# A change to a kernel

A Trainium2 kernel in Tile. Each change is traced through the code before it is run; then its result is given, and at the end why.

## The inputs

From the reference program:

~~~python
kernel_name = 'mk_gnn_ffn_d4_gnn_r32_202eb6'
~~~

The reference program's inputs, by name, type and shape:

~~~text
x: float32 [3125, 256]
src: int32 [50000]
dst: int32 [50000]
L0_gnn_W: float32 [256, 256]
L0_gnn_att_src: float32 [4, 64]
L0_gnn_att_dst: float32 [4, 64]
L0_gnn_bias: float32 [256]
L0_ffn_router_w: float32 [8, 256]
L0_ffn_w1: float32 [8, 256, 256]
L0_ffn_b1: float32 [8, 256]
L0_ffn_w2: float32 [8, 256, 256]
L0_ffn_b2: float32 [8, 256]
L1_gnn_W1: float32 [256, 256]
L1_gnn_a1_src: float32 [4, 64]
L1_gnn_a1_dst: float32 [4, 64]
L1_gnn_W2: float32 [256, 256]
L1_gnn_a2_src: float32 [1, 256]
L1_gnn_a2_dst: float32 [1, 256]
L1_ffn_U_i: float32 [256, 256]
L1_ffn_V_i: float32 [256, 256]
L1_ffn_b_i: float32 [256]
L1_ffn_U_f: float32 [256, 256]
L1_ffn_V_f: float32 [256, 256]
L1_ffn_b_f: float32 [256]
L1_ffn_U_c: float32 [256, 256]
L1_ffn_V_c: float32 [256, 256]
L1_ffn_b_c: float32 [256]
L1_ffn_U_o: float32 [256, 256]
L1_ffn_V_o: float32 [256, 256]
L1_ffn_b_o: float32 [256]
L2_gnn_W1: float32 [256, 256]
L2_gnn_b1: float32 [256]
L2_gnn_W2: float32 [256, 256]
L2_gnn_b2: float32 [256]
L2_gnn_W3: float32 [256, 256]
L2_gnn_b3: float32 [256]
L2_ffn_Wr: float32 [256, 8]
L2_ffn_br: float32 [8]
L2_ffn_ln_g: float32 [8, 256]
L2_ffn_ln_b: float32 [8, 256]
L2_ffn_W1: float32 [8, 256, 1024]
L2_ffn_b1: float32 [8, 1024]
L2_ffn_W2: float32 [8, 1024, 256]
L2_ffn_b2: float32 [8, 256]
L3_gnn_W: float32 [256, 256]
L3_ffn_Wg: float32 [256, 8]
L3_ffn_bg: float32 [8]
L3_ffn_W1: float32 [8, 256, 512]
L3_ffn_b1: float32 [8, 512]
L3_ffn_W2: float32 [8, 512, 256]
L3_ffn_b2: float32 [8, 256]
~~~

## The kernel

This version passes the check below. Parts that the changes do not touch are left out, as marked.

~~~python
from contextlib import ExitStack, nullcontext
import concourse.bass as bass
import concourse.tile as tile
from concourse import mybir
from concourse.ap import dram_disjoint_views
from concourse._compat import with_exitstack
from concourse.masks import make_identity
F32 = mybir.dt.float32
I32 = mybir.dt.int32
BF16 = mybir.dt.bfloat16
FP16 = mybir.dt.float16
AF = mybir.ActivationFunctionType
ALU = mybir.AluOpType
AX = mybir.AxisListType
PSUM = bass.MemoryType.PSUM
DRAM = bass.MemoryType.DRAM
P = 128
N = 3125
NT = 25
NP = NT * P
LAST = N - (NT - 1) * P
D = 256
KD = D // P
NH, HC = 4, 64
E = 8
EP, ET = 125, 400
DUMP = NP * NP
GRP = 5
WIN, HALF = 16, 100
# ... lines 30 to 32 left out
GROUP, MANY = 32, 5
QUAD = P // GROUP
APART = 9
FIRST, SECOND, THIRD = 9, 12, 17
GROUPED = (NT - APART) * QUAD
# ... lines 38 to 40 left out
PAIR = 2
# ... lines 42 to 54 left out
EPS = 1e-5
# ... lines 56 to 59 left out
def even_spans(width, tiles=NT):
    count = -(-tiles // width)
    cuts = [-(-tiles * i // count) for i in range(count + 1)]
    return [(a, b - a) for a, b in zip(cuts, cuts[1:])]
class Net:
    def __init__(self, ctx, tc, w, out):
        self.tc, self.nc, self.w, self.out = tc, tc.nc, w, out
        nc = tc.nc
        const = ctx.enter_context(tc.tile_pool(name="const", bufs=1))
        dram = ctx.enter_context(tc.tile_pool(name="dram", bufs=1, space=DRAM))
# ... lines 70 to 74 left out
        self.expo = const.tile([P, NT], F32, name="expo")
# ... lines 76 to 86 left out
        self.after = const.tile([P, P], F32, name="after")
# ... lines 88 to 108 left out
        self.turned = dram.tile([GROUPED, MANY * P], BF16, name="turned")
# ... lines 110 to 134 left out
        first = counted("first", [P, E], [[EACH, E]], 0, 0)
        counted("place", [P, 1], [[0, 1]], 0, 1)
        rows = counted("rows2", [P, NT, 1], [[2 * P, NT], [0, 1]], 0, 2)
# ... lines 138 to 163 left out
    def pool(self, ctx, name, bufs, **kw):
        if "space" not in kw:
            kw["reuse_waits"] = "tile"
        return ctx.enter_context(self.tc.tile_pool(name=name, bufs=bufs, **kw))
    def load(self, pool, name, shape, rearrange=None, **kw):
        t = pool.tile(shape, F32, name=name)
        src = self.w[name]
        self.nc.sync.dma_start(t, src.rearrange(rearrange, **kw) if rearrange else src)
        return t
# ... lines 173 to 182 left out
        for t0 in range(0, NT - 1, 6):
# ... lines 184 to 196 left out
    def results_by_tile(self, ctx, each=3, ahead=4):
# ... lines 198 to 200 left out
        def load(t0):
            n = min(each, NT - t0)
            got = pool.tile([P, each, 2, D], F32, name="got")
            full = min(n, NT - 1 - t0)
            if full:
                nc.sync.dma_start(
                    got[:, :full],
                    self.results[2 * t0 * P : 2 * (t0 + full) * P, :].rearrange(
                        "(t p r) d -> p t r d", p=P, r=2
                    ),
                )
            if t0 + n == NT:
                nc.sync.dma_start(
                    got[:LAST, n - 1],
                    self.results[2 * (NT - 1) * P : 2 * N, :].rearrange("(p r) d -> p r d", r=2),
                )
            loaded.append(got)
        def add(t):
            while len(loaded) * each < min(t + each * ahead - each + 1, NT):
                load(len(loaded) * each)
# ... lines 221 to 228 left out
        for t0 in range(0, each * ahead, each):
            load(t0)
        return add
    def store_sums(self, t):
        self.nc.scalar.dma_start(self.sums[t * P : (t + 1) * P, :], self.x[:, t, :])
    def load_sums(self):
        for t0, n in spans(3):
            self.nc.sync.dma_start(
                self.x[:, t0 : t0 + n, :],
# ... lines 238 to 273 stand in the diff
            dst, src[:, t, :], mean, rstd, op0=ALU.subtract, op1=ALU.mult
        )
    def normed_by_scalar(self, dst, src, stats, t):
        mean, rstd, less = stats(t)
        self.nc.scalar.activation(dst, src[:, t, :], AF.Identity, scale=rstd, bias=less)
    def inverse_root(self, pool, to, var):
        nc, shape = self.nc, list(to.shape)
        sum_, half, square = [pool.tile(shape, F32, name=f"root{i}") for i in range(3)]
        nc.vector.tensor_scalar(sum_, var, EPS, None, op0=ALU.add)
        nc.vector.tensor_scalar(half, sum_, -0.5, None, op0=ALU.mult)
        nc.vector.tensor_scalar(
            to.bitcast(I32), sum_.bitcast(I32), -0.5, float(0x5F3759DF), op0=ALU.mult, op1=ALU.add
        )
        for i in range(3):
            nc.vector.tensor_mul(square, to, to)
            nc.vector.tensor_mul(square, square, half)
            nc.vector.scalar_tensor_tensor(to, square, 1.5, to, op0=ALU.add, op1=ALU.mult)
    def transposed(self, psum, dst, src):
        nc = self.nc
        pt = psum.tile([P, KD, P], F32, name="tp", padded_shape=[P, 512 // P, P])
        for k in range(KD):
            made = nc.tensor.transpose(pt[:, k, :], src[:, k * P : (k + 1) * P], self.ident)
        nc.scalar.copy(dst, pt)
        return made.ins
    def in_line(self, turn, use, ahead=2):
        for t in range(NT + ahead):
            if t < NT:
                ins = turn(t)
            if t >= ahead:
                with self.tc.issue_after(ins):
                    use(t - ahead)
    def product(self, ps, xt, wt):
        for k in range(KD):
            self.nc.tensor.matmul(ps, xt[:, k, :], wt[:, k, :], start=(k == 0), stop=(k == KD - 1))
    def edges_by_window(self, ctx, c, keep):
        nc = self.nc
        psum = self.pool(ctx, "tabps", 2, space=PSUM)
# ... lines 311 to 320 left out
        def number(name, pattern, rows=P, to=None, channel=0):
# ... lines 322 to 351 left out
        row = c.tile([HALF, 3], I32, name="row")
        first = c.tile([HALF, 3], F32, name="first")
# ... lines 354 to 365 left out
        for m, cut in ((HALF, slice(0, 2)), (GROUPED, slice(2, 3))):
# ... lines 367 to 370 left out
        nc.vector.tensor_scalar(first, first, 0.0, None, op0=ALU.max)
        nc.vector.tensor_copy(row, first)
        nc.vector.tensor_scalar(row, row, RUN.bit_length() - 1, None, op0=ALU.logical_shift_right)
        rows = c.tile([HALF, 3, MANY], I32, name="rows")
# ... lines 375 to 423 left out
        for of, to in ((source, self.from_), (rel, self.within)):
# ... lines 425 to 436 left out
        part = c.tile(sides, I32, name="part")
# ... lines 438 to 464 left out
        turned = []
# ... lines 466 to 537 left out
        for t0, n in spans(4):
# ... lines 539 to 553 left out
        few, two, some = 8, 2, 4
        block, end = 2 * P // WIN, NT * P // WIN
        now = {}
# ... lines 557 to 618 left out
            before = c.tile([P, P], F32, name="before")
# ... lines 620 to 656 left out
                    first = wk.tile([EP, block], F32, name="first")
# ... lines 658 to 672 left out
        psum = self.pool(ctx, "degpsum", 1, space=PSUM)
# ... lines 674 to 689 left out
        for t0 in range(0, ET, eight):
# ... lines 691 to 705 left out
    def table_columns(self, pool, t0, n, width, loops, few=GRP):
# ... lines 707 to 739 left out
    def attention_weights(self, pool, name, att, nh):
# ... lines 741 to 748 left out
        for i, a in enumerate(att):
            row = self.load_row(pool, a, D).rearrange("p (h c) -> p h c", h=nh)
# ... lines 751 to 787 left out
        for t0, n in spans(5):
# ... lines 789 to 807 left out
    def sweep(self, ctx, name, nh, psum, hv, target, begin, step, finish, apart):
# ... lines 809 to 815 left out
        chunks = even_spans(wide, apart.start)
        steps = 0
        q, rest = target_rows(*chunks[0]), apart.rest
        for i, (t0, n) in enumerate(chunks):
# ... lines 820 to 822 left out
            for s in range(NT):
                v = []
                for h in range(nh):
# ... lines 826 to 828 left out
                    nc.vector.scalar_tensor_tensor(
                        to, q[:, h, :w], hv[:, s, h, D // nh + 1 : D // nh + 2], cols[s],
                        op0=ALU.max, op1=ALU.mult,
                    )
                    v.append(to)
                step(acc, s, v)
                steps += n
                apart.upto(apart.share + (1 - apart.share) * steps / (apart.start * NT))
                for _ in range(apart.pace):
                    if rest and s > 0:
                        rest.pop(0)()
                if s == NT - 6 and i + 1 < len(chunks):
                    following = target_rows(*chunks[i + 1])
            rest += finish(t0, n, acc)
            q = following
        apart.upto(2)
        while rest:
            rest.pop(0)()
    def missed(self, pool, psum, name, den, need, flag):
        nc = self.nc
        nh = den.shape[-1]
        low = pool.tile([P, NT, nh], F32, name=name + "low")
        nc.vector.tensor_scalar(low, den, TINY, None, op0=ALU.is_gt)
        nc.vector.tensor_scalar(low, low, -1.0, 1.0, op0=ALU.mult, op1=ALU.add)
        nc.vector.tensor_mul(low, low, need.unsqueeze(2).to_broadcast([P, NT, nh]))
# ... lines 854 to 857 left out
        nc.vector.tensor_copy(self.flags[:, flag : flag + 1], pc[:1, :1])
    def attend4(self, ctx, name, psum, hv, target, loops, need, flag, done, rows, times,
                ready=None, ahead=None):
# ... lines 861 to 864 left out
        small, source = hv[:, :, :, HC], hv[:, :, :, HC + 1]
# ... lines 866 to 873 left out
        def step(acc, s, v):
            first, last, w = s == 0, s == NT - 1, v[0].shape[-1]
            made = None
            for h in (1, 0, 3, 2):
                r = h % 2 * HC
                with self.tc.issue_after(made) if made else nullcontext():
                    made = nc.tensor.matmul(
                        acc[h // 2][r : r + HC, :w], hv[:, s, h, :HC], v[h],
                        start=first, stop=last, tile_position=(0, r),
                    ).ins
# ... lines 884 to 906 left out
        def finish_apart(t, acc):
            inv = two.tile([P, 1, nh], F32, name="inv1")
            inverse(inv, acc[:, :, HC].unsqueeze(1), t, 1)
            pieces = numbers(t, acc[:, :, :HC], inv[:, 0, :])
            first = t - (t - apart.start) % PAIR
            if ready and (t == NT - 1 or t - first == PAIR - 1):
                apart.rest += ready(psum, first, t - first + 1)
            return pieces
        apart = GatheredAttention(self, ctx, name, psum, rows, target, times, finish_apart)
        if ahead:
            ahead(apart)
        accp = self.pool(ctx, name + "acc", 1, space=PSUM)
        def finish(t0, n, acc):
# ... lines 920 to 936 left out
            pieces = [sums]
            for j in range(n):
                more = []
                pieces.append(lambda j=j, more=more: more.extend(rows(j)))
                pieces += [lambda i=i, more=more: more[i]() if i < len(more) else None
                           for i in range(2)] if not loops else []
            for j in range(0, n if ready else 0, PAIR):
                pieces += ready(psum, t0 + j, min(PAIR, n - j))
# ... lines 945 to 951 stand in the diff
        accp = self.pool(ctx, name + "acc", 5, space=PSUM)
        target = self.prepare(one, psum, name, 1, hv, rows)
        dens = one.tile([P, NT, 1], F32, name=name + "dens")
        def begin(n):
            return [accp.tile([P, 512], F32, name="acc") for j in range(n)]
        def step(acc, s, v):
            for j, a in enumerate(acc):
                nc.tensor.matmul(
                    a[:, : D + 1], v[0][:, j * P : (j + 1) * P], hv[:, s, 0, : D + 1],
                    start=(s == 0), stop=(s == NT - 1),
                )
        def end(t, acc):
            den = dens[:, t, :]
            nc.vector.tensor_copy(den, acc[:, D : D + 1])
            inv = two.tile([P, 1], F32, name="inv")
# ... lines 967 to 977 stand in the diff
        self.sweep(ctx, name, 1, psum, hv, target, begin, step, finish, apart)
        self.missed(two, psum, name, dens, need, flag)
    def gnn0(self, experts):
        nc, x = self.nc, self.x
        with ExitStack() as ctx:
            c = self.pool(ctx, "g0const", 1)
            wk = self.pool(ctx, "g0work", 2)
            hv = c.tile([P, NT, NH, HC + 2], F32, name="g0hv")
# ... lines 986 to 988 left out
            with ExitStack() as edges_too, ExitStack() as early:
                with self.tc.using_default_side("right"):
# ... lines 991 to 993 left out
                wt = self.attention_weights(
                    pc, "L0_gnn_W", [f"L0_gnn_att_{side}" for side in ("src", "dst")], NH
# ... lines 996 to 999 left out
                psum = self.pool(early, "g0projps", 4, space=PSUM)
                z = pc.tile([P, ROW], F32, name="z")
                nc.vector.memset(z, 0.0)
                nc.sync.dma_start(self.results[2 * NP : 2 * NP + P, :], z[:, :D])
                nc.sync.dma_start(self.slots[0:P, :], z)
                stats = self.norm_stats(pc, x)
                xts = {}
                def turn(t):
                    xn = pw.tile([P, D], F32, name="xn")
                    self.normed(xn, x, stats, t)
                    xts[t] = pw.tile([P, KD, P], F32, name="xt")
                    xts["normed"] = nc.vector.scalar_tensor_tensor(
                        x[:, t, :], x[:, t, :], -1.0, xn, op0=ALU.add, op1=ALU.add
                    ).ins
                    return self.transposed(psum, xts[t], xn)
                self.in_line(turn, lambda t: self.values(psum, xts[t], wt, hv, t))
                self.edges_by_column(work, keep, xts["normed"], *edges)
                target = self.prepare(prep, psum, "g0a", NH, hv, self.scored[0])
                early.close()
                experts.begin(ctx)
                self.first_attention(experts, wk, hv, target, bias, keep, edges_too, loads)
    def first_attention(self, experts, wk, hv, target, bias, keep, edges, loads):
        nc, x = self.nc, self.x
        def done(t, num, inv):
            rows = wk.tile([P, NH, HC], F32, name="rows")
# ... lines 1025 to 1035 left out
        with ExitStack() as inner:
            psum = self.pool(inner, "g0aps", 3, space=PSUM)
            def ahead(apart):
                with ExitStack() as ctx, self.tc.using_default_side("right"):
                    windows = self.table(ctx, keep, psum)
                    for i, window in enumerate(windows):
                        window()
                        apart.share = 0.55 * (i + 1) / len(windows)
                        apart.upto(apart.share)
                        if apart.rest:
                            apart.rest.pop(0)()
                edges.close()
                for load in loads:
                    load()
            self.attend4(
                inner, "g0a", psum, hv, target, True, self.real, 1, done, self.scored[0],
# ... lines 1052 to 1058 stand in the diff
            need = c.tile([P, NT], F32, name="need")
            nc.vector.tensor_scalar(need, self.deg, 1.0, None, op0=ALU.is_gt)
            hv2 = c.tile([P, NT, 1, D + 2], F32, name="g1bhv")
            wt2 = self.attention_weights(
                c, "L1_gnn_W2", [f"L1_gnn_a2_{side}" for side in ("src", "dst")], 1
            )
            with ExitStack() as first:
# ... lines 1066 to 1068 left out
                with ExitStack() as inner, self.tc.using_default_side("right"):
                    pc = self.pool(inner, "g1proj", 1)
                    pw = self.pool(inner, "g1projwork", 4)
                    psum = self.pool(inner, "g1projps", 6, space=PSUM)
                    results = self.results_by_tile(inner)
                    wt = self.attention_weights(
                        pc, "L1_gnn_W1", [f"L1_gnn_a1_{side}" for side in ("src", "dst")], NH
                    )
                    stats = self.norm_stats(pc, x, ready=results)
                    xts = {}
                    def turn(t):
                        xn = pw.tile([P, D], F32, name="xn")
                        self.normed_by_scalar(xn, x, stats, t)
                        xts[t] = pw.tile([P, KD, P], F32, name="xt")
                        return self.transposed(psum, xts[t], xn)
                    self.in_line(turn, lambda t: self.values(psum, xts[t], wt, hv1, t))
                psum = self.pool(first, "g1aps", 3, space=PSUM)
                def between(t, num, inv):
                    rows = wk.tile([P, NH, HC], F32, name="rows")
# ... lines 1088 to 1091 left out
                    xt = wk.tile([P, KD, P], F32, name="ht")
                    return [
                        lambda: self.transposed(psum, xt, rows.rearrange("p h c -> p (h c)")),
                        lambda: self.values(psum, xt, wt2, hv2, t),
                    ]
                target = self.prepare(c1, psum, "g1a", NH, hv1, self.scored[1])
                self.attend4(
                    first, "g1a", psum, hv1, target, False, need, 2, between, self.scored[1],
                    (SECOND, 25.1, 16.0, 355.0, 1),
                )
            def done(t, num, inv):
                nc.vector.scalar_tensor_tensor(
                    x[:, t, :], num, inv, x[:, t, :], op0=ALU.mult, op1=ALU.add
# ... lines 1105 to 1114 stand in the diff
        self.product(ph[:, :D], xt, wt)
        vals = hv[:, t, :, 0:HC]
        nc.scalar.copy(vals, ph[:, :D].rearrange("p (h c) -> p h c", c=HC))
        a_src, a_src02, a_dst = scores
        for a, to in ((att[0], a_src), (att[1], a_dst)):
# ... lines 1120 to 1126 left out
    def attend(self, ctx, name, nh, loops, hv, scores, done):
# ... lines 1128 to 1134 left out
        accp = self.pool(ctx, name + "acc", 1, space=PSUM)
        psum = self.pool(ctx, name + "ps", 3, space=PSUM)
        for t0, n in spans(wide):
# ... lines 1138 to 1214 left out
                rows = two.tile([P, NH, HC], F32, name="rows")
# ... lines 1216 to 1219 left out
    def layer_tiles(self, pool, name, nh):
        hv = pool.tile([P, NT, NH, HC + 1], F32, name=name + "hv")
# ... lines 1222 to 1224 left out
    def gnn0_general(self):
        nc, x = self.nc, self.x
        with ExitStack() as ctx:
            c = self.pool(ctx, "gen_g0const", 1)
            wk = self.pool(ctx, "gen_g0work", 2)
            hv, scores = self.layer_tiles(c, "gen_g0", NH)
            bias = self.load_row(c, "L0_gnn_bias", D)
            with ExitStack() as inner:
# ... lines 1233 to 1237 left out
                stats = self.norm_stats(pc, x)
                for t in range(NT):
                    xn = pw.tile([P, D], F32, name="xn")
                    self.normed(xn, x, stats, t)
                    xt = pw.tile([P, KD, P], F32, name="xt")
# ... lines 1243 to 1274 left out
                        xn = pw.tile([P, D], F32, name="xn")
                        self.normed(xn, x, stats, t)
                        xt = pw.tile([P, KD, P], F32, name="xt")
# ... lines 1278 to 1294 left out
        for t0, n in even_spans(wide):
# ... lines 1296 to 1307 left out
    def convolve_rows(self, cpool, accp, loops, hs, done, ready, loads):
        nc = self.nc
        wide = 2
        step, waiting = 0, []
        for t0, n in spans(wide):
# ... lines 1313 to 1327 left out
            for s in range(NT):
# ... lines 1329 to 1334 left out
                while waiting and waiting[0][0] <= step:
                    waiting.pop(0)[1]()
            for t in range(n):
                done(t0 + t, [acc[t][:, i * D : (i + 1) * D] for i in range(len(hs.shape) - 2)])
            for lag, piece in ready(t0, n):
                waiting.append((step + lag, piece))
            waiting.sort(key=lambda entry: entry[0])
        return [piece for _, piece in loads + waiting]
    def gcn(self, name, weights, biases, loops, experts, split=True):
        nc, x = self.nc, self.x
        with ExitStack() as ctx:
            held = ctx.enter_context(ExitStack())
# ... lines 1347 to 1361 left out
            bs = [self.load(c, b, [P, KD]) for b in biases[:-1]]
# ... lines 1363 to 1373 left out
            stats = self.norm_stats(c, x)
# ... lines 1375 to 1381 left out
            def turn(t):
                xn = wk.tile([P, D], F32, name="xn")
                self.normed_by_scalar(xn, x, stats, t)
                xts[t] = wk.tile([P, KD, P], F32, name="xt")
                return self.transposed(psum, xts[t], xn)
# ... lines 1387 to 1398 left out
            for i in range(len(weights) - 1):
# ... lines 1400 to 1404 left out
                def done(t0, n, acc, i=i, after=after, next_layer=next_layer):
                    w = n * P
                    agg = aggs.tile([P, KD, 4 * P], F32, name="agg")
                    for f in range(KD):
                        a = agg[:, f, :w]
                        nc.vector.tensor_mul(a, acc[f][:, :w], dis[:, t0 * P : t0 * P + w])
                        nc.scalar.activation(a, a, AF.Relu, bias=bs[i][:, f : f + 1])
# ... lines 1412 to 1420 left out
                self.convolve(cpool, accp, loops, hs, done)
# ... lines 1422 to 1425 left out
            loads = [(10 + i * 360 // len(loads), load) for i, load in enumerate(loads)]
# ... lines 1427 to 1436 left out
            def ready(t0, n):
                pieces = experts.front(psum, t0, n)
                if t0 + n == NT - 1:
                    lags = [1] + [16 + j for j in range(n)] + [20, 23, 25]
                else:
                    lags = [2] + [34 + 4 * j for j in range(n)] + [46, 58, 70]
                lags += lags[-1:] * (len(pieces) - len(lags))
                if t0 + n == CERTAIN:
                    lags[-1] += 32
                return zip(lags, pieces)
# ... lines 1447 to 1453 stand in the diff
        W = NG * J
        G, L = GROUPS, CHUNK
# ... lines 1456 to 1475 stand in the diff
            moved = c.tile([P, 2, G, J], F32, name="moved")
            start_t = c.tile([P, 2, KD, R], F32, name="startt")
            def quarters(pz, stationary, moving, start, stop):
                for q in range(Q):
                    s = stationary[q] if isinstance(stationary, list) else stationary
                    m = moving if len(moving.shape) == 2 else moving[:, q, :]
                    made = nc.tensor.matmul(
                        pz[q * R : (q + 1) * R, :], s, m,
                        start=start, stop=stop, tile_position=(0, q * R),
# ... lines 1485 to 1499 stand in the diff
                        pz = psz.tile([P, W], F32, name="px", padded_shape=[P, 512])
                        for k in range(KD):
                            quarters(pz, steps[:, k, g, s, :], us[:, k], k == 0, k == KD - 1)
                        nc.vector.tensor_add(pre[:, g, s, :], pz, bs)
            with ExitStack() as inner:
# ... lines 1505 to 1511 stand in the diff
                nc.vector.memset(hist[:, :, L - 1], 0.0)
                def before_h(g, s):
                    pz = psum[g].tile([P, W], F32, name="pz", padded_shape=[P, 512])
                    made = nc.tensor.matmul(
                        pz, self.ident, pre[:, g, s, :], start=True, stop=False
                    )
                    return pz, made.ins
                def round_(begin=0):
                    first = wk.tile([P, 2, J], F32, name="first")
                    celt = wk.tile([P, KD, R], F32, name="celt")
                    nc.vector.tensor_copy(start_t[:, 0, :, 1:], hist[:, 1, L - 1, :, 0 : R - 1])
                    nc.vector.transpose(celt.rearrange("p k r -> p (k r)"), ends[:, 1, 1, :])
                    nc.vector.tensor_copy(start_t[:, 1, :, 1:], celt[:, :, 0 : R - 1])
# ... lines 1525 to 1532 left out
                    def carried(g):
                        to = wk.tile([P, J], F32, name=f"hc{g}")
# ... lines 1535 to 1537 left out
                    for g in range(G):
                        tile, last = before_h(g, begin)
                        pz.append(tile)
                    for s in range(begin, L):
                        for g in range(G):
                            with self.tc.issue_after(last):
                                for k in range(KD):
                                    made = quarters(
                                        pz[g], ht[g][:, k, :], vs[:, k], False, k == KD - 1
# ... lines 1547 to 1559 left out
                            now = wk.tile([P, J], F32, name=f"cell{g}")
                            made = nc.vector.scalar_tensor_tensor(
# ... lines 1562 to 1586 left out
                for b in range(0, R, R // 2):
                    cut = slice(b, b + R // 2)
# ... lines 1589 to 1619 left out
class GatheredAttention:
    def __init__(self, net, ctx, name, psum, rows, target, times, done):
        self.net, self.rows, self.done, self.psum = net, rows, done, psum
# ... lines 1623 to 1645 left out
        self.rest, self.share = [], 0
        self.got, self.columns, self.waiting = [], {}, []
        for t in range(self.start, NT):
            now, state = delay + (t - self.start) * each, {}
            for j in range(MANY):
                self.waiting.append(
                    (now + (j + 1) / MANY * each,
                     lambda t=t, j=j, state=state: self.some(t, j, state))
                )
            self.waiting.append((now + each + 6.0, lambda t=t, state=state: self.end(t, state)))
        self.waiting.sort(key=lambda entry: entry[0])
        self.fetch(AHEAD)
    def fetch(self, upto):
        nc, nh = self.net.nc, self.nh
        for n in range(len(self.got), min(upto, (NT - self.start) * MANY)):
            t, j = self.start + n // MANY, n % MANY
            if j == 0:
                to = self.columns[t] = self.work.tile([P, MANY * P], BF16, name="columns")
                w = (t - APART) * QUAD
                nc.sync.dma_start(
                    to,
                    self.net.turned[w : w + QUAD, :].unsqueeze(1).to_broadcast(
# ... lines 1668 to 1671 left out
            for g in range(QUAD):
                index = self.net.from_[:, (t - APART) * QUAD + g, j : j + 1]
                nc.gpsimd.indirect_dma_start(
                    out=tile[:, g, :], out_offset=None, in_=self.rows,
                    in_offset=bass.IndirectOffsetOnAxis(ap=index, axis=0),
                )
            self.got.append(tile)
    def upto(self, share):
        self.now = share * self.whole
        while self.waiting and self.waiting[0][0] <= self.now:
            self.waiting.pop(0)[1]()
    def begin(self, t, state):
        net, nc, nh, work = self.net, self.net.nc, self.nh, self.work
        four = [P, QUAD * MANY, GROUP]
        hot = state["hot"] = work.tile(four, F32, name="hot")
        w = (t - APART) * QUAD
        within = net.within[:, w : w + QUAD, :].rearrange("p g j -> p (g j)")
        nc.vector.tensor_tensor(
            hot, within.unsqueeze(2).to_broadcast(four),
            net.places.unsqueeze(1).to_broadcast(four), op=ALU.is_equal,
        )
        columns = self.columns.pop(t)
        nc.vector.tensor_scalar(columns, columns, net.within32, None, op0=ALU.is_equal)
# ... lines 1695 to 1702 left out
        factor = state["factor"] = work.tile([P, MANY, QUAD, nh], F32, name="factor")
        nc.vector.tensor_reduce(
            factor.rearrange("p j g h -> p (j g) h"),
# ... lines 1706 to 1709 left out
    def some(self, t, j, state):
# ... lines 1711 to 1714 left out
        rows = self.got[n].rearrange("p g (h c) -> p g h c", h=nh)
        factor = state["factor"][:, j]
        nc.vector.tensor_max(factor, factor, rows[:, :, :, width + 1])
        if j % 2:
            for g in range(QUAD):
                for h in range(nh):
                    part = rows[:, g, h, : width + 1]
                    nc.scalar.mul(part, part, factor[:, g, h : h + 1])
        else:
            part = rows[:, :, :, : width + 1]
# ... lines 1725 to 1728 left out
        made = None
        for g in reversed(range(QUAD)):
            with self.net.tc.issue_after(made) if made else nullcontext():
                made = nc.tensor.matmul(
# ... lines 1733 to 1738 left out
    def end(self, t, state):
        nh = self.nh
        acc = state["acc"][:, : D + 2 * nh].rearrange("p (h c) -> p h c", h=nh)
        for i, piece in enumerate(self.done(t, acc)):
            self.waiting.append((self.now + 4.0 * (i + 1), piece))
        self.waiting.sort(key=lambda entry: entry[0])
class Experts:
    def __init__(self, net, ctx, name, hid, router, w1, b1, w2, b2, bias=None, gain=None,
                 shift=None, keep_tokens=False, weighted=True, store=False, early=0, ahead=0,
                 more=0):
        self.net, self.nc, self.tc, self.name, self.hid = net, net.nc, net.tc, name, hid
# ... lines 1750 to 1753 left out
        self.ctx = ctx
# ... lines 1755 to 1768 left out
        self.upto = c.tile([P, E], F32, name="upto")
# ... lines 1770 to 1782 left out
        self.wk = self.net.pool(ctx, self.name + "front", 2)
# ... lines 1784 to 1804 left out
    def normalized(self, src, dsts):
        nc, n = self.nc, len(src)
        mv = self.wk.tile([P, PAIR, 2], F32, name="mv")
        for j, x in enumerate(src):
            st = self.wk.tile([P, 6], F32, name="bnst")
            nc.vector.bn_stats(st, x)
            nc.vector.bn_aggr(mv[:, j, :], st)
        rstd = self.wk.tile([P, PAIR], F32, name="rstd")
# ... lines 1813 to 1818 left out
        nc, net, x = self.nc, self.net, self.net.x
        few = PAIR
        ts = slice(t0, t0 + n)
        src = [x[:, t, :] for t in range(t0, t0 + n)]
# ... lines 1823 to 1826 left out
            rows = got["rows"] = self.sends.tile([P, few, ROW], F32, name="rows")
# ... lines 1828 to 1830 left out
                plain = got["plain"] = self.big.tile([P, few, D], F32, name="plain")
# ... lines 1832 to 1838 left out
        def turn(j):
            net.transposed(bank(), got["xnt"][:, j], got["tokens"][j])
            if self.keep:
                nc.vector.tensor_add(src[j], src[j], got["tokens"][j])
# ... lines 1843 to 1887 left out
            nc.vector.tensor_copy(got["rows"][:, :n, D + 1 : D + 2], slots[:, :, 1:])
# ... lines 1889 to 1957 left out
        pieces = [norm] + [lambda j=j: turn(j) for j in range(n)] + [route, place]
# ... lines 1959 to 2090 left out
        nc.vector.tensor_scalar(start, start, float(P), None, op0=ALU.mult)
# ... lines 2092 to 2118 left out
        cuts = []
# ... lines 2120 to 2155 left out
    def load(self, i):
        nc, net, hid = self.nc, self.net, self.hid
        rows = self.slot_rows.tile([P, 2, ROW], F32, name="slots")
        for j in range(self.size(i)):
            at = nc.values_load(
                self.regs[0:1, i, 2 + j : 3 + j], SP_ONLY, min_val=0, max_val=E * EACH - P,
                skip_runtime_bounds_check_because="clamped on the chip",
            )
            nc.sync.dma_start(rows[:, j, :], net.slots[bass.ds(at, P), :])
        e = nc.values_load(
            self.regs[0:1, i, 0:1], SP_ONLY, min_val=0, max_val=E - 1,
            skip_runtime_bounds_check_because="clamped on the chip",
        )
        first = self.firsts.tile([P, self.first_part.shape[-1]], F32, name="first")
        nc.sync.dma_start(
            first, self.first_part[bass.ds(e, 1), :, :].rearrange("e p c -> (e p) c")
        )
        self.state[i] = {
            "rows": rows, "w1": first[:, : 2 * hid], "par": first[:, 2 * hid : -D],
            "shift": first[:, -D:],
        }
    def run(self, planned=False, rest=()):
        nc, net, tc, x = self.nc, self.net, self.tc, self.net.x
        hid = self.hid
        nhc = hid // P
        with ExitStack() as ctx:
# ... lines 2182 to 2202 left out
            def turn(i):
                st, n = state[i], size(i)
                xt = st["xt"] = wk.tile([P, KD, 2, P], F32, name="xt")
                pt = psum.tile([P, KD, 2, P], F32, name="tp")
                for k in range(KD):
                    for j in range(n):
                        nc.tensor.transpose(
                            pt[:, k, j, :], st["rows"][:, j, k * P : (k + 1) * P], net.ident
                        )
                if self.own:
                    for k in range(KD):
                        nc.scalar.activation(
                            xt[:, k, :n, :], pt[:, k, :n, :], AF.Identity,
                            scale=st["par"][:, nhc + k : nhc + k + 1],
                            bias=st["par"][:, nhc + KD + k : nhc + KD + k + 1],
                        )
                else:
                    nc.scalar.copy(xt[:, :, :n, :], pt[:, :, :n, :])
                at = 2 * i if n == 2 else PAIRS + i
                own = st["rows"][:, :n, D]
                if not self.store:
                    own = tos.tile([P, 2], F32, name="own")[:, :n]
                    nc.vector.tensor_tensor(
                        own, st["rows"][:, :n, D + 1], self.numbers[:, at : at + n],
                        op=ALU.is_equal,
                    )
                    nc.vector.tensor_add(own, own, st["rows"][:, :n, D])
                elif self.weighted:
                    second = tos.tile([P, 2], I32, name="second")[:, :n]
                    nc.vector.tensor_tensor(
                        second, st["rows"][:, :n, D + 1], self.numbers[:, at : at + n],
                        op=ALU.is_equal,
                    )
                    part = st["part"] = self.shares[:, at : at + n]
                    nc.vector.tensor_copy(part, st["rows"][:, :n, D + 2])
                    nc.vector.copy_predicated(part, second, st["rows"][:, :n, D + 3])
                mine = st["mine"] = self.result_rows[:, at : at + n]
                nc.vector.copy_predicated(mine, self.valid[:, at : at + n], own)
            def expand(i):
# ... lines 2242 to 2248 left out
                for m0 in range(0, nhc, 2):
                    ph = psh.tile([P, 2, 2, P], F32, name="ph")
                    for m in range(m0, m0 + 2):
                        for k in range(KD):
                            made = nc.tensor.matmul(
# ... lines 2254 to 2264 left out
            def shrink(i):
                st, n = state.pop(i), size(i)
                py = psy.tile([P, 2, D], F32, name="py")
# ... lines 2268 to 2274 left out
                made = nc.vector.tensor_add(
# ... lines 2276 to 2282 left out
                rows = tos.tile([P, 2], I32, name="to")
# ... lines 2284 to 2302 left out
            for i in range(SURE + 2):
# ... lines 2304 to 2308 left out
                rest = rest[some:]
# ... lines 2310 to 2324 left out
def last_blocks(net, name):
# ... lines 2326 to 2335 left out
    with ExitStack() as part:
        f3 = Experts(
            net, part, "f3" + name, 512, "L3_ffn_Wg", "L3_ffn_W1", "L3_ffn_b1", "L3_ffn_W2",
# ... lines 2339 to 2341 left out
def general(net):
# ... lines 2343 to 2346 left out
    with ExitStack() as part:
        f0 = first_experts(net, part, "f0general")
        net.gnn0_general()
        with ExitStack() as ctx:
            psum = net.pool(ctx, "gen_f0ps", 2, space=PSUM)
            f0.begin(ctx)
            for t0, n in spans(PAIR):
                for piece in f0.front(psum, t0, n):
                    piece()
        for load in f0.open_weights():
            load()
        f0.run()
    with ExitStack() as part:
        add = net.results_by_tile(part)
# ... lines 2361 to 2363 left out
    net.recurrence("gen_l", general=True)
    last_blocks(net, "general")
@with_exitstack
def gnn_ffn_kernel(ctx: ExitStack, tc: tile.TileContext, w, out: bass.AP):
    net = Net(ctx, tc, w, out)
    nc = tc.nc
    with ExitStack() as part:
# ... lines 2371 to 2378 stand in the diff
        total = c.tile([1, 1], F32, name="total")
        nc.vector.tensor_reduce(total, net.flags, AX.X, ALU.add)
        bad = c.tile([1, 1], I32, name="bad")
        nc.vector.tensor_copy(bad, total)
        again = nc.values_load(bad[0:1, 0:1], min_val=0, max_val=2**20)
    with tc.If(again > 0):
        general(net)
def laid_out(inputs):
# ... lines 2387 to 2407 left out
    ):
        first = a.pop(w1)
        first = first.reshape(E, KD, P, -1).transpose(0, 2, 1, 3).reshape(E, P, -1)
        params = [a.pop(k).transpose(1, 0, 2) for k in parts]
        second = np.broadcast_to(a.pop(b2)[:, None, :], (E, P, D))
# ... lines 2413 to 2415 left out
    for part, to in (("U", "lstm_u"), ("V", "lstm_v"), ("b", "lstm_b")):
# ... lines 2417 to 2440 left out
~~~

## The check

Each version is built for the chip and then run in the instruction-level simulator with its race detector on. The run must end, and the outputs must be finite and agree with the reference within bounds. A version can fail by a data race, a semaphore race, a deadlock, NaN or inf, wrong values, a read of memory that it has not written, or a refusal by the build. The simulator fills memory that was never written with NaN and refuses most reads of bytes that still belong to an earlier tile. Tile gives a tile its slot at its first write; tiles of one tag take their slots in the order in which the code first writes them, while other ready work may be reordered; a deadlock over slots is found when the kernel is built.

## Change 1, to the kernel above

~~~diff
--- before.py
+++ after.py
@@ -238,36 +238,40 @@
                 self.sums[t0 * P : (t0 + n) * P, :].rearrange("(t p) d -> p t d", p=P),
             )
     def norm_stats(self, pool, src, plain=False, ready=None):
-        nc, few = self.nc, 5
-        made = []
-        def make(t0):
-            mv = pool.tile([P, few, 2], F32, name=f"mv{t0}")
-            rstd = pool.tile([P, few], F32, name=f"rstd{t0}")
-            for j in range(few):
-                if ready is not None:
-                    ready(t0 + j)
-                st = pool.tile([P, 6], F32, name="bnst")
-                nc.vector.bn_stats(st, src[:, t0 + j, :])
-                nc.vector.bn_aggr(mv[:, j, :], st)
-            if plain:
-                self.inverse_root(pool, rstd, mv[:, :, 1])
-            else:
-                nc.vector.tensor_scalar(rstd, mv[:, :, 1], EPS, None, op0=ALU.add)
-                self.last_pow = nc.gpsimd.tensor_tensor(
-                    rstd, rstd, self.expo[:, :few], op=ALU.pow
-                ).ins
-            less = pool.tile([P, few], F32, name=f"less{t0}")
-            nc.vector.scalar_tensor_tensor(
-                less, mv[:, :, 0], -1.0, rstd, op0=ALU.mult, op1=ALU.mult
-            )
-            made.append((mv, rstd, less))
+        made = {}
+        cuts = [0, 2, *range(5, NT + 1, 5)]
         def of(t):
-            while len(made) * few < min(t + 3, NT):
-                make(len(made) * few)
-            mv, rstd, less = made[t // few]
-            j = t % few
-            return mv[:, j, 0:1], rstd[:, j : j + 1], less[:, j : j + 1]
+            while len(made) < min(t + 3, NT):
+                t0 = len(made)
+                few = cuts[cuts.index(t0) + 1] - t0
+                made.update(self.stats_of(pool, src, range(t0, t0 + few), plain, ready))
+            return made[t]
         return of
+    def stats_of(self, pool, src, tiles, plain=False, ready=None):
+        nc, few, t0 = self.nc, len(tiles), tiles[0]
+        mv = pool.tile([P, few, 2], F32, name=f"mv{t0}")
+        rstd = pool.tile([P, few], F32, name=f"rstd{t0}")
+        for j, t in enumerate(tiles):
+            if ready is not None:
+                ready(t)
+            st = pool.tile([P, 6], F32, name="bnst")
+            nc.vector.bn_stats(st, src[:, t, :])
+            nc.vector.bn_aggr(mv[:, j, :], st)
+        if plain:
+            self.inverse_root(pool, rstd, mv[:, :, 1])
+        else:
+            nc.vector.tensor_scalar(rstd, mv[:, :, 1], EPS, None, op0=ALU.add)
+            self.last_pow = nc.gpsimd.tensor_tensor(
+                rstd, rstd, self.expo[:, :few], op=ALU.pow
+            ).ins
+        less = pool.tile([P, few], F32, name=f"less{t0}")
+        nc.vector.scalar_tensor_tensor(
+            less, mv[:, :, 0], -1.0, rstd, op0=ALU.mult, op1=ALU.mult
+        )
+        return {
+            t: (mv[:, j, 0:1], rstd[:, j : j + 1], less[:, j : j + 1])
+            for j, t in enumerate(tiles)
+        }
     def normed(self, dst, src, stats, t):
         mean, rstd, less = stats(t)
         self.nc.vector.tensor_scalar(
@@ -945,7 +949,7 @@
             return pieces
         self.sweep(ctx, name, nh, psum, hv, target, begin, step, finish, apart)
         self.missed(two, psum, name, dens, need, flag)
-    def attend1(self, ctx, name, psum, hv, need, flag, done, rows, times):
+    def attend1(self, ctx, name, psum, hv, need, flag, done, rows, times, ready):
         nc = self.nc
         one = self.pool(ctx, name + "one", 1)
         two = self.pool(ctx, name + "two", 2)
@@ -967,11 +971,11 @@
             nc.vector.tensor_scalar(inv, den, 1e-37, None, op0=ALU.max)
             nc.vector.reciprocal(inv, inv)
             done(t, acc[:, :D], inv)
-            return []
+            return ready([t])
         def finish(t0, n, acc):
             for j in range(n):
                 end(t0 + j, acc[j])
-            return []
+            return ready(range(t0, t0 + n))
         apart = GatheredAttention(
             self, ctx, name, psum, rows, target, times, lambda t, acc: end(t, acc[:, 0, :])
         )
@@ -1052,7 +1056,7 @@
                 (FIRST, 30.0, 6.0, 450.0, 2), experts.front, ahead,
             )
             experts.schedule(self.pool(inner, "g0plan", 1))
-    def gnn1(self):
+    def gnn1(self, held):
         nc, x = self.nc, self.x
         with ExitStack() as ctx:
             c = self.pool(ctx, "g1const", 1)
@@ -1105,10 +1109,12 @@
                 )
             with ExitStack() as inner:
                 psum = self.pool(inner, "g1bps", 2, space=PSUM)
+                made, turned = self.open_recurrence(held, psum)
                 self.attend1(
                     inner, "g1b", psum, hv2, need, 3, done, self.scored[2],
-                    (THIRD, 25.1, 16.0, 219.0, 1),
-                )
+                    (THIRD, 25.1, 16.0, 219.0, 1), turned,
+                )
+            return made
     def project(self, pool, psum, xt, t, wt, att, nh, hv, scores):
         nc = self.nc
         ph = psum.tile([P, 512], F32, name="tp")
@@ -1447,7 +1453,52 @@
             rest = self.convolve_rows(cpool, accp, loops, hs, add, ready, loads)
             held.close()
             experts.run(rest=rest)
-    def recurrence(self, name, general=False):
+    def recurrence_weights(self, c):
+        nc = self.nc
+        Q, R, NG = 4, 32, 3
+        J = D // Q
+        W = NG * J
+        us = self.load(c, "lstm_u", [P, KD, Q, W], "(k p) q g j -> p k q (g j)", p=P)
+        vs = self.load(c, "lstm_v", [P, KD, Q, W], "p k q g j -> p k q (g j)")
+        bs = c.tile([P, W], F32, name="bs")
+        for q in range(Q):
+            row = self.w["lstm_b"][:, q].rearrange("o g j -> o (g j)")
+            nc.sync.dma_start(bs[q * R : (q + 1) * R, :], row.to_broadcast([R, W]))
+        nc.vector.tensor_scalar(bs[:, : 2 * J], bs[:, : 2 * J], 0.5, None, op0=ALU.mult)
+        for t, first, rest in ((us, 0.5, 1.0), (vs, 0.25, 0.5)):
+            for cut, factor in ((slice(0, 2 * J), first), (slice(2 * J, W), rest)):
+                if factor != 1.0:
+                    for k in range(KD):
+                        nc.vector.tensor_scalar(
+                            t[:, k, :, cut], t[:, k, :, cut], factor, None, op0=ALU.mult
+                        )
+        return us, vs, bs, None
+    def open_recurrence(self, ctx, psum):
+        with self.tc.using_default_side("right"):
+            c = self.pool(ctx, "lfirst", 1)
+            wk = self.pool(ctx, "lfirstwork", 3)
+        us, vs, bs, _ = self.recurrence_weights(c)
+        xt = c.tile([P, KD, NP], F32, name="xt")
+        def turned(tiles):
+            stats = {}
+            def turn(t):
+                xn = wk.tile([P, D], F32, name="xn")
+                self.normed_by_scalar(xn, self.x, stats.get, t)
+                return xn
+            def first():
+                stats.update(self.stats_of(wk, self.x, tiles, True))
+            pieces = [first, lambda: None]
+            for t in tiles:
+                xn = []
+                pieces.append(lambda t=t, xn=xn: xn.append(turn(t)))
+                pieces.append(
+                    lambda t=t, xn=xn: self.transposed(
+                        psum, xt[:, :, t * P : (t + 1) * P], xn[0]
+                    )
+                )
+            return pieces
+        return (us, vs, bs, xt), turned
+    def recurrence(self, name, general=False, turned=None):
         nc, x = self.nc, self.x
         Q, R, NG = 4, 32, 3
         J = D // Q
@@ -1456,20 +1507,7 @@
         T = G * R * L
         with ExitStack() as ctx:
             c = self.pool(ctx, name + "const", 1)
-            us = self.load(c, "lstm_u", [P, KD, Q, W], "(k p) q g j -> p k q (g j)", p=P)
-            vs = self.load(c, "lstm_v", [P, KD, Q, W], "p k q g j -> p k q (g j)")
-            bs = c.tile([P, W], F32, name="bs")
-            for q in range(Q):
-                row = self.w["lstm_b"][:, q].rearrange("o g j -> o (g j)")
-                nc.sync.dma_start(bs[q * R : (q + 1) * R, :], row.to_broadcast([R, W]))
-            nc.vector.tensor_scalar(bs[:, : 2 * J], bs[:, : 2 * J], 0.5, None, op0=ALU.mult)
-            for t, first, rest in ((us, 0.5, 1.0), (vs, 0.25, 0.5)):
-                for cut, factor in ((slice(0, 2 * J), first), (slice(2 * J, W), rest)):
-                    if factor != 1.0:
-                        for k in range(KD):
-                            nc.vector.tensor_scalar(
-                                t[:, k, :, cut], t[:, k, :, cut], factor, None, op0=ALU.mult
-                            )
+            us, vs, bs, xt = turned or self.recurrence_weights(c)
             pre = c.tile([P, G, L, W], F32, name="pre")
             hist = c.tile([P, G, L, KD, R], F32, name="hist")
             ends = c.tile([P, 2, G, J], F32, name="ends")
@@ -1485,15 +1523,16 @@
                     )
                 return made.ins
             with ExitStack() as inner:
-                wk = self.pool(inner, name + "projwork", 3)
-                xt = self.pool(inner, name + "projx", 1).tile([P, KD, NP], F32, name="xt")
-                psum = self.pool(inner, name + "projps", 4, space=PSUM)
                 psz = self.pool(inner, name + "projpz", 4, space=PSUM)
-                stats = self.norm_stats(wk, x, plain=True)
-                for t in range(NT):
-                    xn = wk.tile([P, D], F32, name="xn")
-                    self.normed(xn, x, stats, t)
-                    self.transposed(psum, xt[:, :, t * P : (t + 1) * P], xn)
+                if xt is None:
+                    wk = self.pool(inner, name + "projwork", 3)
+                    xt = self.pool(inner, name + "projx", 1).tile([P, KD, NP], F32, name="xt")
+                    psum = self.pool(inner, name + "projps", 4, space=PSUM)
+                    stats = self.norm_stats(wk, x, plain=True)
+                    for t in range(NT):
+                        xn = wk.tile([P, D], F32, name="xn")
+                        self.normed(xn, x, stats, t)
+                        self.transposed(psum, xt[:, :, t * P : (t + 1) * P], xn)
                 steps = xt[:, :, :T].rearrange("p k (b g s) -> p k g s b", g=G, s=L)
                 for g in range(G):
                     for s in range(L):
@@ -1505,7 +1544,7 @@
                 wk = self.pool(inner, name + "work", 3)
                 psum = [self.pool(inner, f"{name}ps{g}", 2, space=PSUM) for g in range(G)]
                 pst = self.pool(inner, name + "pst", 1, space=PSUM)
-                hall = c.tile([P, KD, NP], F32, name="hall")
+                hall = xt if turned else c.tile([P, KD, NP], F32, name="hall")
                 nc.gpsimd.memset(hall[:, :, T:], 0.0)
                 nc.vector.memset(ends, 0.0)
                 nc.vector.memset(start_t, 0.0)
@@ -2371,8 +2410,8 @@
         f0 = first_experts(net, part, "f0")
         net.gnn0(f0)
         f0.run(planned=True)
-    net.gnn1()
-    net.recurrence("l")
+    with ExitStack() as part:
+        net.recurrence("l", turned=net.gnn1(part))
     last_blocks(net, "")
     with ExitStack() as part:
         c = net.pool(part, "last", 1)
~~~

### Trace

1. Hunks in order.
 - `norm_stats` and `stats_of`: groups of 2, 3, 5, 5, 5, 5 tiles replace fives. Tags `mv{t0}`, `rstd{t0}`, `less{t0}`, `bnst`, `root{i}`; results held in a dict by tile.
 - `attend1`: new argument `ready`; `end` and `finish` return pieces.
 - `gnn1(held)`: opens the recurrence pools before the last attention and returns `made`.
 - `recurrence_weights`: the old load and scaling code moved, with a fourth result `None`.
 - `open_recurrence`: right-side pools `lfirst` (1 buffer) and `lfirstwork` (3), tile `xt`, closure `turned`, PSUM tag `tp` in `g1bps`.
 - `recurrence`: takes the tuple, skips its normalisation, sets `hall = xt`.
 - Entry: an `ExitStack` spans both calls.

2. Statistics groups. `cuts` is [0, 2, 5, 10, 15, 20, 25]. At t=0 the bound is 3: t0=0 makes tiles 0–1, then t0=2 makes 2–4, length 5. At t=3 the bound is 6 and t0=5 gives 5–9. At t=18 the bound is 21, so t0=20 gives 20–24, length 25. At t=24 the bound is min(27, 25)=25 and nothing is made. Every `len(made)` on entry is a member of `cuts`, so `cuts.index` never raises. `ready(t)` still sees 0, 1, 2, ... in order, as `results_by_tile` expects. `self.expo[:, :few]` has NT=25 columns, enough for 5.

3. Tags with mixed shapes. `root{i}` now takes [P,2], [P,3] and [P,5] within one tag on the general path, at most 20 bytes a partition. Slots of a tag take the largest size, and all of these fall under one 32-byte pad. No slot is too small.

4. Are all 25 tiles of `xt` written before use? `sweep` with start THIRD=17 calls `finish` for each chunk of tiles 0–16, and `rest += finish(t0, n, acc)` extends `apart.rest`. Each chunk gives 2+2n pieces. With n=4 that is 10, popped one per step where `s > 0`, 24 chances. Those of the last chunk run in `while rest: rest.pop(0)()`. Tiles 0–16 are covered.

5. The apart tiles, 17–24, are more delicate: `end` appends pieces at `self.now + 4.0 * (i + 1)`, and `upto` runs only entries no later than `self.now`. If `end(24)` first ran inside `apart.upto(2)`, its pieces would be dated after `now` and never run, leaving `xt` columns 3072–3199 unwritten. So the times matter.
 The call has (THIRD, 25.1, 16.0, 219.0, 1). The unpacking is left out, but `delay + (t - self.start) * each` and `share * self.whole` fit 25.1, 16.0 and 219.0. For t=24: now = 25.1 + 7·16 = 137.1; `end` is at 137.1+16+6 = 159.1. A trip adds n of 17·25=425 steps, about 219·4/425 ≈ 2.1 units, so `end(24)` runs by about 161.2. Its four pieces fall due by 165.2, 169.2, 173.2 and 177.2, and the last trip reaches share 1, that is 219. All run inside the sweep. The suspicion closes on the number 219.

6. Order of the pieces against the producer. In `end`, `done(t, acc[:, :D], inv)` writes `x[:, t, :]`, and only then does `ready([t])` build pieces. In `finish`, all `end` calls come first. So `bn_stats` on `src[:, t, :]` reads the final x, and Tile tracks that dependency. `stats.get` returns (mean, rstd, less) because `first` leads the list, and entries of equal list keep growing times, so the sort cannot put `turn` before `first`. `xn[0]` exists since the append lambda precedes the transpose lambda. `t` and `xn` are bound as defaults; `stats` is a fresh dict for each call of `turned`.

7. Slots in `lfirstwork`. A tile `xn` lives from its `turn` piece to its transpose piece. The chunk list holds one at most. Apart tiles are 16 units apart with turn and transpose 4 apart, so a second is the most expected. Two live tiles against 3 buffers: no wait in a circle. `mv{t0}`, `rstd{t0}`, `less{t0}` are used once for each t0, so none is overwritten before its later read. `root` and `bnst` die inside `stats_of`.

8. PSUM. `transposed` uses tag `tp`, padded to one bank, from `g1bps` with 2 buffers; `accp` takes 5 banks. Seven are visible; the tags used by `prepare`, `missed` and the gathered accumulator are left out. If those share `tp`, nothing grows; if `tp` were a new tag, 2 more banks would make 9. In g1a, `transposed` and `prepare` both draw on `g1aps`, whose 3 buffers would become 6 with a second tag beside at least two `acc` banks and the gathered accumulator. That suggests one shared tag, as `project` also names its tile `tp`. A piece waiting for a `tp` slot waits on a reader, such as `scalar.copy` in `transposed`, that does not itself need a `tp` slot. Hidden names keep a residue of doubt.

9. SBUF. New: `xt` 2·3200·4 = 25600 bytes, `us` and `vs` 2·4·192·4 = 6144 each, `bs` 768: 38656. The work pool adds 3 KiB of `xn` and some KiB of small tiles. At that point the `first` stack, with `hv1` (the g1a values, 25·4 heads of about 66 columns, near 26 KB), its target and its work tiles, is closed. The full total cannot be formed from the printed lines. In `recurrence` the need falls: `xt` and `hall` were two tiles of 25600 and are now one.

10. Pool lifetimes. `lfirst` and `lfirstwork` sit on the right side and belong to `held`, closing after `recurrence`. The left pools of `gnn1` close earlier. Code of the passing version also closes a right-side stack (`edges.close()` in `ahead`) while left pools opened later remain, so the sides are independent. `psum` closes with `inner` after every piece has run, per steps 4 and 5.

11. `hall = xt`. The readers of `xt` are `steps[:, k, g, s, :]` in the projection, all in the first inner block filling `pre`. The first writer as `hall` is `nc.gpsimd.memset(hall[:, :, T:], 0.0)`, on columns the projection does not read, but which scalar copies wrote; it is one tile, so Tile orders WAW and WAR. The later `hall` writes are left out, but they follow the projection in code, and `before_h` reads `pre`, not `xt`. GpSimd touches SBUF only here, which is legal.

12. Operands. `normed_by_scalar` runs ACT Identity with [P,1] fp32 scale and bias from SBUF; the Trainium skill's ScalarE page gives func(scale·in+bias), which is x·rstd − mean·rstd, the same value as `normed`. Identity is filler in the table sets. The statistics are still the `plain` kind.

13. General path. `recurrence("gen_l", general=True)` leaves `turned` None: `None or self.recurrence_weights(c)` yields xt None, the old block runs, and `hall` is its own tile. Scaled weights are reloaded from DRAM, so nothing is scaled twice.

14. Weighing. No certain fault stands. The riskiest new access is the read of `xt`'s last columns, closed by 219.0 leaving room after `end(24)` near 161. What remains is room in SBUF and the hidden PSUM tags, then slot order. Forecast: it passes.

Verdict before the run: it passes the check (chance of passing: 77 in 100).

### Result

The version read memory that it had not written, or went out of bounds.

~~~text
RuntimeError: Attempt to read data for sbuf tensor xt_13825 (id: 1699) accessed memory that's potentially conflicting with
  - xn_10202 (line 1084, id: 1336)
~~~

## Trying a fix

The message says that a read of `xt` met bytes still belonging to `xn`, made at line 1084, the g1 projection's `turn`; the read is likely the recurrence's projection of `open_recurrence`'s `xt`, with columns never written. Step 5 took 25.1 as the delay and 16.0 as `each`. The unpacking is left out; the likely order is the reverse. Then tile 24 starts at 16 + 7·25.1 = 191.7 and its `end` stands at 222.8, beyond 219. It runs only in `apart.upto(2)`, where `now` is 438, and its four pieces are dated 442 to 454. No later call runs them. Formerly `end` in `attend1` returned nothing, so `return ready([t])` exposed the loss. A repair must also run pieces that the final drain creates. Doing it in `sweep` holds for every order and tuning of `times`.

~~~diff
--- before.py
+++ after.py
@@ -846,5 +846,5 @@
             rest += finish(t0, n, acc)
             q = following
-        apart.upto(2)
+        apart.upto(float("inf"))
         while rest:
             rest.pop(0)()
~~~

With `now` infinite, a piece dated `now + 4.0 * (i + 1)` is still due, and the stable sort keeps the four in order, so tile 24 reaches `xt` before `g1bps` closes. At most one `xn` waits in `rest` beside one from the drain, against three buffers. The other sweeps gain only pieces that they would have lost. What remains open is the guessed tuple order and a fault in `hall = xt` or the right-side pools that this one hid. Chance of passing: 82 in 100.

The patched version passed the check.

The run confirms that the loss lay in the final drain: with only `apart.upto(float("inf"))` changed, the check passes, `hall = xt` and the right-side pools included. It does not prove the order of `times`, which the try guessed and marked likely, and the patched version was not run on a chip. The patch cures the fault and gives up nothing of the change. `now` stays infinite afterwards, which no printed line reads again.

## Why change 1 failed

The rule is in the code: `upto` sets `self.now` once and runs only entries dated no later, while `end` dates new pieces after `now`. A finite last call can therefore leave pieces behind. Before the change `end` in `attend1` finished with `return []`, so there was nothing to lose.

For SECOND the same likely order puts `end(24)` at 348.3, before 355, so its pieces are already queued when the drain starts. For FIRST it would fall at 6 + 16·30 + 6 = 492, past 450; whether `numbers` returns any pieces there is not printed, though `if not loops` in `finish` suggests that it returns none.

A chip would be harmed: the last tile's recurrence input would be stale bytes (not run).

The trace in hindsight. Step 5 went wrong. It found the exact mechanism, "its pieces would be dated after `now` and never run", then closed it by reading 25.1 as `delay` and 16.0 as `each`, an order that no printed line gives. The resulting 159.1 was an assumption used as a fact, and step 14 rested the pass on it.

Trying the other order takes one line: 222.8 against 219. The two printed calls with 25.1 favour it. With 25.1 as `each`, 8 tiles end at 216.8 of 219 and SECOND's 13 at 342.3 of 355; the order chosen leaves about 60 and 116 units idle, which should have drawn notice.

Step 4's cover of tiles 0–16 holds, and so does step 6's order within a list. Step 11 took `xt` as fully written because of step 5. Step 10's "after every piece has run" was false for the same reason, and step 7's 16 units between apart tiles came from the same likely misreading, though its count of live tiles does not depend on it. The risk also needed no timing to suspect: in the failing version no loop that empties `waiting` followed `upto(2)`.

To carry over. When a change makes a deferred callback return further pieces, check that the final flush empties the queue, including entries dated from the flush's own clock. If the order of unprinted timing fields decides it, try both orders before closing.
